# A change to a kernel

A Trainium2 kernel in Tile. Each change is traced through the code before it is run; then its result is given, and at the end why.

## The inputs

From the reference program:

~~~python
kernel_name = 'mk_recurrent_d1_jaxref_r4_b70172'
_drawn_inputs = setup_inputs
def setup_inputs(seed: int=0):
    np.random.seed(seed)
    _w = jnp.asarray
    def _L0_attn_setup():
        import jax, jax.numpy as jnp
        import numpy as np
        NUM_HEADS = 16
        key = jax.random.key(seed)
        ks = jax.random.split(key, 11)
        B, S, D = (4, 256, 256)
        M = 128
        hd = D // NUM_HEADS
        s = 0.02
        return {'x': jax.random.normal(ks[0], (B, S, D), jnp.float32), 'Wq': jax.random.normal(ks[1], (D, D), jnp.float32) * s, 'bq': jax.random.normal(ks[2], (D,), jnp.float32) * s, 'Wk': jax.random.normal(ks[3], (D, D), jnp.float32) * s, 'bk': jax.random.normal(ks[4], (D,), jnp.float32) * s, 'Wv': jax.random.normal(ks[5], (D, D), jnp.float32) * s, 'bv': jax.random.normal(ks[6], (D,), jnp.float32) * s, 'Wo': jax.random.normal(ks[7], (D, D), jnp.float32) * s, 'bo': jax.random.normal(ks[8], (D,), jnp.float32) * s, 'rel_k': jax.random.normal(ks[9], (2 * M + 1, hd), jnp.float32), 'rel_v': jax.random.normal(ks[10], (2 * M + 1, hd), jnp.float32)}
    _L0_attn_in = _L0_attn_setup()
    def _L0_ffn_setup():
        import jax, jax.numpy as jnp
        import numpy as np
        D = 256
        H = 1024
        E = 8
        B, N = (2, 512)
        key = jax.random.key(seed)
        ks = jax.random.split(key, 5)
        x = jax.random.normal(ks[0], (B, N, D), dtype=jnp.float32)
        W1 = jax.random.normal(ks[1], (E, D, H), dtype=jnp.float32) / np.sqrt(D)
        W2 = jax.random.normal(ks[2], (E, H, D), dtype=jnp.float32) / np.sqrt(H)
        Wg = jax.random.normal(ks[3], (D, E), dtype=jnp.float32) / np.sqrt(D)
        bg = jax.random.normal(ks[4], (E,), dtype=jnp.float32) * 0.01
        return {'x': x, 'W1': W1, 'W2': W2, 'Wg': Wg, 'bg': bg}
    _L0_ffn_in = _L0_ffn_setup()
    _d = {'L0_attn_x': _L0_attn_in['x'], 'L0_attn_Wq': _L0_attn_in['Wq'], 'L0_attn_bq': _L0_attn_in['bq'], 'L0_attn_Wk': _L0_attn_in['Wk'], 'L0_attn_bk': _L0_attn_in['bk'], 'L0_attn_Wv': _L0_attn_in['Wv'], 'L0_attn_bv': _L0_attn_in['bv'], 'L0_attn_Wo': _L0_attn_in['Wo'], 'L0_attn_bo': _L0_attn_in['bo'], 'L0_attn_rel_k': _L0_attn_in['rel_k'], 'L0_attn_rel_v': _L0_attn_in['rel_v'], 'L0_ffn_W1': _L0_ffn_in['W1'], 'L0_ffn_W2': _L0_ffn_in['W2'], 'L0_ffn_Wg': _L0_ffn_in['Wg'], 'L0_ffn_bg': _L0_ffn_in['bg']}
    _x0 = _d['L0_attn_x']
    _d['L0_attn_x'] = jax.random.normal(jax.random.fold_in(jax.random.key(seed), 1), (2, 2048, 256), dtype=_x0.dtype)
    del _x0
    return _d
def setup_inputs(seed=0):
    import zlib
    import numpy as np
    out = dict(_drawn_inputs(seed))
    spreads = {}
    factors = {'L0_attn_Wq': 4.998,
     'L0_attn_bq': 8.0,
     'L0_attn_Wk': 8.0,
     'L0_attn_bk': 64.0,
     'L0_attn_Wv': 8.0,
     'L0_attn_bv': 25.07,
     'L0_attn_bo': 7.984,
     'L0_attn_rel_k': 4.4,
     'L0_ffn_bg': 7.518}
    for name, (base, spread) in spreads.items():
        noise = np.random.default_rng([zlib.crc32(name.encode()), seed]).standard_normal(out[name].shape)
        drawn = base * np.exp(spread * noise) if base else spread * noise
        out[name] = jnp.asarray(drawn.astype(out[name].dtype))
    for name, factor in factors.items():
        out[name] = (out[name] * factor).astype(out[name].dtype)
    return out
~~~

## The kernel

This version passes the check below. Parts that the changes do not touch are left out, as marked.

~~~python
from contextlib import ExitStack
import concourse.bass as bass
import concourse.tile as tile
from concourse import mybir
from concourse._compat import with_exitstack
from concourse.masks import make_identity
F32 = mybir.dt.float32
I32 = mybir.dt.int32
AF = mybir.ActivationFunctionType
ALU = mybir.AluOpType
AX = mybir.AxisListType
PSUM = bass.MemoryType.PSUM
DRAM = bass.MemoryType.DRAM
P = 128
HEADS = 16
HD = 16
HG = 4
NG = HEADS // HG
ONE = 30
RIGHT = 31
SUM = 16
MASS = 17
VW = MASS + 1
LOW = -3.0e38
GREATEST = 1e20
EPS = 1e-5
TB = 512
TE = 256
@with_exitstack
def attn_moe_gate_kernel(
    ctx: ExitStack,
    tc: tile.TileContext,
    x: bass.AP,
    wq: bass.AP,
    wk: bass.AP,
    wv: bass.AP,
    wo: bass.AP,
    bq: bass.AP,
    bk: bass.AP,
    bv: bass.AP,
    bo: bass.AP,
    relk: bass.AP,
    relk_cols: bass.AP,
    ones_rows: bass.AP,
    relv: bass.AP,
    relv_ends: bass.AP,
    relv_cols: bass.AP,
    w1: bass.AP,
    w2: bass.AP,
    wg: bass.AP,
    bg: bass.AP,
    out: bass.AP,
):
    nc = tc.nc
    B, S, D = x.shape
    T = B * S
    E, _, H = w1.shape
    ND, NH, NT = D // P, H // P, T // P
    NC, NQ = S // P, S // TB
    CB = TB // P
    xf = x.flatten_outer_dims()
# ... lines 62 to 147 stand in the diff
                        lhsT=xnT[:, k, t * P : (t + 1) * P],
                        rhs=wg_t[:, k, :],
# ... lines 150 to 165 stand in the diff
        )
        top = ln1.tile([P, NT, 1], F32, name="top")
        nc.vector.tensor_reduce(top, lg, AX.X, ALU.max)
        key = ln1.tile([P, NT, E], F32, name="key")
        nc.vector.tensor_tensor(key, lg, top.to_broadcast([P, NT, E]), ALU.is_equal)
        nc.vector.tensor_tensor(
            key, key, rank.unsqueeze(1).to_broadcast([P, NT, E]), ALU.mult
        )
        top2 = ln1.tile([P, NT, 1], F32, name="top2")
# ... lines 175 to 193 stand in the diff
        step = 1
        while step < NT:
            nxt = ln1.tile([P, NT, E], F32, name=f"run{step}")
            nc.vector.tensor_copy(nxt[:, :step, :], run[:, :step, :])
            nc.vector.tensor_tensor(nxt[:, step:, :], run[:, step:, :], run[:, : NT - step, :], ALU.add)
            run, step = nxt, step * 2
        ni = ln1.tile([P, E], I32, name="ni")
        nc.vector.tensor_scalar(ni, run[:, NT - 1, :], float(TE - 1), None, ALU.add)
        bits = TE.bit_length() - 1
# ... lines 203 to 216 stand in the diff
        nc.vector.tensor_tensor(at, at, first.unsqueeze(1).to_broadcast([P, NT, E]), ALU.add)
        nc.vector.tensor_tensor(at, at, onehot, ALU.mult)
# ... lines 219 to 229 stand in the diff
            ends.unsqueeze(1).to_broadcast([P, NE, E]),
            begin.unsqueeze(2).to_broadcast([P, NE, E]),
            ALU.is_le,
        )
# ... lines 234 to 456 stand in the diff
        with ExitStack() as own:
            _attention(own, again)
    def _attention(own, again):
        accp = own.enter_context(tc.tile_pool(name="sacc", bufs=1))
        gop = own.enter_context(tc.tile_pool(name="gout", bufs=2))
        gpp = own.enter_context(tc.tile_pool(name="gprod", bufs=1))
        kvp = own.enter_context(tc.tile_pool(name="kv", bufs=2))
        qrp = own.enter_context(tc.tile_pool(name="qr", bufs=2))
        rp = own.enter_context(tc.tile_pool(name="r", bufs=3))
        bandp = own.enter_context(tc.tile_pool(name="band", bufs=2))
        wrtp = own.enter_context(tc.tile_pool(name="wrt", bufs=1))
        smp = own.enter_context(tc.tile_pool(name="small", bufs=2))
        exps = own.enter_context(tc.tile_pool(name="exps", bufs=18))
        finp = own.enter_context(tc.tile_pool(name="fin", bufs=2))
        outp = own.enter_context(tc.tile_pool(name="outp", bufs=2))
        scr = own.enter_context(tc.tile_pool(name="scr", bufs=3, space=DRAM))
        sps = own.enter_context(tc.tile_pool(name="sps", bufs=5, space=PSUM))
        avps = own.enter_context(tc.tile_pool(name="avps", bufs=1, space=PSUM))
        mps = own.enter_context(tc.tile_pool(name="mps", bufs=2, space=PSUM))
        own.enter_context(tc.manual_schedule())
        groups, units, chunks, accs = {}, {}, {}, {}
        def load_q(U):
            G, u = divmod(U, NQ)
            b, g = divmod(G, NG)
            q = q_homes[U % 3]
            t0 = b * S + u * TB
            for j in range(HG):
                h = g * HG + j
                nc.sync.dma_start(
                    out=q[32 * j : 32 * j + HD, :], in_=q_d[h * HD : (h + 1) * HD, t0 : t0 + TB]
                )
                nc.sync.dma_start(
                    out=q[32 * j + ONE : 32 * j + 32, :], in_=qx_d[2 * h : 2 * h + 2, t0 : t0 + TB]
                )
            units[U] = {"G": G, "c0": u * CB, "q": q}
        def load_kv(G):
            b, g = divmod(G, NG)
            kT = k_homes[G % 2]
            for j in range(HG):
                h = g * HG + j
                nc.sync.dma_start(
                    out=kT[32 * j : 32 * j + HD, :],
# ... lines 499 to 505 stand in the diff
            if stage == 0:
                yt = gates[i] = gop.tile([P, CB * D], F32, name="yt")
                for c in range(CB):
                    t = i * CB + c
                    nc.gpsimd.indirect_dma_start(
                        out=yt[:, c * D : (c + 1) * D],
                        out_offset=None,
                        in_=ys_d,
                        in_offset=bass.IndirectOffsetOnAxis(ap=slot[:, t : t + 1], axis=0),
                    )
                return
            yt = gates.pop(i)
            gt = gpp.tile([P, CB * D], F32, name="gt2")
            nc.scalar.activation(gt, yt, AF.Tanh, scale=0.5)
            nc.gpsimd.tensor_scalar(gt, gt, 0.5, 0.5, ALU.mult, ALU.add)
            nc.gpsimd.tensor_tensor(gt, gt, yt, ALU.mult)
            nc.sync.dma_start(out=gate_d[:, i * CB * D : (i + 1) * CB * D], in_=gt)
        def chunk_of(n):
            if n not in chunks:
                un = units[n // CB]
                c = un["c0"] + n % CB
                lo, hi = max(c - 1, 0), min(c + 2, NC)
                far = [(a, True) for a in range(lo)] + [(a, False) for a in range(hi, NC)]
                chunks[n] = {
                    "un": un, "gr": groups[un["G"]], "c": c, "i": n % CB, "lo": lo, "hi": hi,
                    "f0": lo - c + 1, "f1": hi - c + 1, "far": far,
                }
            return chunks[n]
        def off_band(n):
            ch = chunk_of(n)
            q, kT, i = ch["un"]["q"], ch["gr"]["kT"], ch["i"]
            banks = -(-len(ch["far"]) // CB)
            most = smp.tile([P, HG, CB], F32, name="most")
            for s in range(banks):
                keys = ch["far"][s * CB : (s + 1) * CB]
                for j in range(HG):
                    ps = sps.tile([P, TB], F32, name="sp")
                    to = 0
                    for left in (True, False):
                        these = [a for a, side in keys if side == left]
                        if these:
                            rows, w = RIGHT if left else RIGHT + 1, len(these) * P
                            nc.tensor.matmul(
                                ps[:, to : to + w],
                                lhsT=q[32 * j : 32 * j + rows, chunk(i)],
                                rhs=kT[32 * j : 32 * j + rows, these[0] * P : these[0] * P + w],
                                start=True,
# ... lines 553 to 556 left out
            nc.vector.tensor_reduce(stat[:, n, :, 1:2], most[:, :, :banks], AX.X, ALU.max)
        def rel_scores(n, j):
# ... lines 559 to 562 left out
            ps = sps.tile([P, TB], F32, name="sp")
# ... lines 564 to 591 left out
        def band_scores(n, j):
# ... lines 593 to 603 left out
            def drain():
                r = ch["r"][:, j, f0 * P : f1 * P]
                nc.vector.tensor_tensor_reduce(
# ... lines 607 to 609 left out
                    scale=1.0,
# ... lines 611 to 622 left out
        def band_weights(n, heads):
            ch = chunk_of(n)
            r, f0, f1 = ch["r"], ch["f0"], ch["f1"]
            for j in heads:
                nc.scalar.activation(
# ... lines 628 to 630 left out
                    bias=shifts[n % (2 * CB)][:, j, ONE : ONE + 1],
# ... lines 632 to 652 left out
        def turn_band(n, part):
# ... lines 654 to 664 left out
            dst = ch["wt"][:, part * HG : (part + 1) * HG, :]
            nc.vector.tensor_copy(dst, ps)
            if part == nf - 1 and f1 == 3:
                ch["wm"] = bandp.tile([P, HG, P], F32, name="wm")
                nc.gpsimd.affine_select(
                    out=ch["wm"],
                    in_=ch["wt"][:, : HG * nf, :].rearrange("p (j f) q -> p j f q", f=nf)[:, :, nf - 1, :],
                    compare_op=ALU.is_ge,
                    fill=0.0,
                    base=0,
                    pattern=[[0, HG], [-1, P]],
                    channel_multiplier=1,
                )
        def turn_rel(n, pair):
# ... lines 679 to 685 left out
            dst = ch["wrt"][:, 2 * pair : 2 * pair + 2, :, :]
# ... lines 687 to 690 left out
        def band_values(n):
# ... lines 692 to 697 left out
            def add(lhsT, rhs, start=False, stop=False):
# ... lines 699 to 715 left out
        def far_tiles(U):
            c0 = units[U]["c0"]
            tiles = [[(kc, 0, TB, RIGHT, 0)] for kc in range(0, c0 - 1)]
# ... lines 719 to 728 left out
        def far_scores(U, tile_, j, exs):
            un = units[U]
            q, kT = un["q"], groups[un["G"]]["kT"]
# ... lines 732 to 745 left out
        def far_values(U, piece, exs):
# ... lines 747 to 749 left out
            cols = MASS if rows == RIGHT else VW
# ... lines 751 to 766 left out
        def finish(U, stage):
            un = units[U]
            o, c0 = un["o"], un["c0"]
            b, g = divmod(un["G"], NG)
            if stage == 0:
# ... lines 772 to 779 left out
                eng = nc.vector if U == NU - 1 else nc.gpsimd
# ... lines 781 to 784 left out
            if g == NG - 1 and stage < 2:
                t0 = b * NC + c0 + 2 * stage
# ... lines 787 to 790 left out
                xt = outp.tile([P, 2, D], F32, name="xo")
# ... lines 792 to 821 left out
            gt, xt = un["ends", stage - 2]
            eng = nc.vector if U == NU - 1 else nc.gpsimd
# ... lines 824 to 863 left out
        while n < NCH or values or any(queues) or n <= NCH + 2 * CB + 1:
            U, i = divmod(n, CB)
            G, m = divmod(n, NC)
            live = n < NCH
            if i == 0 and 0 < U <= NU:
                tiles = far_tiles(U - 1)
# ... lines 870 to 911 left out
            for k in range(steps):
                drains, filled = [], []
# ... lines 914 to 923 left out
                filled = []
# ... lines 925 to 927 left out
                drains = [what(*args) for _, _, what, args, _ in filled]
# ... lines 929 to 939 left out
                for kind, j, _, args, last in filled:
                    if kind == 0 and len(args[3]) == HG and not args[3].get("given"):
                        Uv, t, _, exs = args
                        exs["given"] = True
                        pieces = list(halves(t))
# ... lines 945 to 948 left out
    with (
        tc.tile_pool(name="flag", bufs=1) as fp,
        tc.tile_pool(name="flagps", bufs=1, space=PSUM) as fps,
# ... lines 952 to 958 left out
        ps = fps.tile([P, 1], F32, name="count")
        nc.tensor.matmul(ps, lhsT=every, rhs=least, start=True, stop=True)
# ... lines 961 to 970 left out
def _layout(i):
    import numpy as np
    a = {k[3:]: np.asarray(v) for k, v in i.items()}
    D = a["attn_x"].shape[-1]
    ones_rows = np.zeros((HG, 32), a["attn_bk"].dtype)
# ... lines 976 to 978 left out
    relk = np.zeros((HG, 32, ext.shape[0]), rk.dtype)
    relk[:, :HD, :] = ext.T
    cols = np.zeros((HG, 32, 2), rv.dtype)
# ... lines 982 to 993 left out
        "relk_cols": np.tile(rk[[0, -1]].T, (P // HD, 1)),
# ... lines 995 to 1008 left out
    arrays, args = {}, {}
# ... lines 1010 to 1012 left out
        args[name] = nc.dram_tensor(
            f"in_{name}_dram", a.shape, mybir.dt.from_np(a.dtype), kind="ExternalInput"
        ).ap()
# ... lines 1016 to 1020 left out
~~~

## The check

Each version is built for the chip and then run in the instruction-level simulator with its race detector on. The run must end, and the outputs must be finite and agree with the reference within bounds. A version can fail by a data race, a semaphore race, a deadlock, NaN or inf, wrong values, a read of memory that it has not written, or a refusal by the build. The simulator fills memory that was never written with NaN and refuses most reads of bytes that still belong to an earlier tile. Tile gives a tile its slot at its first write; tiles of one tag take their slots in the order in which the code first writes them, while other ready work may be reordered; a deadlock over slots is found when the kernel is built.

## Change 1, to the kernel above

~~~diff
--- before.py
+++ after.py
@@ -62,86 +62,153 @@
     of = out.flatten_outer_dims()
     const = ctx.enter_context(tc.tile_pool(name="const", bufs=1))
     dram = ctx.enter_context(tc.tile_pool(name="dram", bufs=1, space=DRAM))
-    ident = const.tile([P, P], F32, name="ident")
-    make_identity(nc, ident)
-    eps_t = const.tile([P, 1], F32, name="eps_t")
-    nc.vector.memset(eps_t, EPS)
-    wg_t = const.tile([P, ND, E], F32, name="wg_t")
-    nc.sync.dma_start(out=wg_t, in_=wg.rearrange("(k p) e -> p k e", p=P))
-    bg_t = const.tile([P, E], F32, name="bg_t")
-    nc.sync.dma_start(out=bg_t, in_=bg.partition_broadcast(P))
-    rank = const.tile([P, E], F32, name="rank")
-    for e in range(E):
-        nc.vector.memset(rank[:, e : e + 1], float(E - e))
+    NE = T // TE + E - 1
+    NUSE = NE - 4
+    AE = TE // P
+    NB = NE * AE
+    NCH = B * NG * NC
+    NU = NCH // CB
+    NI = T // TB
+    xn_d = dram.tile([T, D], F32, name="xn_d")
+    gate_d = dram.tile([P, NT * D], F32, name="gate_d")
+    ys_d = dram.tile([NE * TE, D], F32, name="ys_d")
+    q_d = dram.tile([D, T], F32, name="q_d")
+    qx_d = dram.tile([2 * HEADS, T], F32, name="qx_d")
+    k_d = dram.tile([D, T], F32, name="k_d")
+    v_d = dram.tile([NI * P, NG * CB * HG * VW], F32, name="v_d")
+    qr_d = [dram.tile([P, HG * TB], F32, name=f"qr_d{n}") for n in range(3)]
     def load(name, shape, src, pool=const):
         t = pool.tile(shape, F32, name=name)
         nc.gpsimd.dma_start(out=t, in_=src)
         return t
+    ident = const.tile([P, P], F32, name="ident")
+    eps_t = const.tile([P, 1], F32, name="eps_t")
+    wg_t = const.tile([P, ND, E], F32, name="wg_t")
+    bg_t = const.tile([P, E], F32, name="bg_t")
+    rank = const.tile([P, E], F32, name="rank")
     rve = const.tile([P, 2, HD], F32, name="rve")
-    NE = T // TE + E - 1
-    NUSE = NE - 4
-    AE = TE // P
-    gate_d = dram.tile([P, NT * D], F32, name="gate_d")
-    xs_d = dram.tile([NE * TE, D], F32, name="xs_d")
-    ys_d = dram.tile([NE * TE, D], F32, name="ys_d")
-    q_d = dram.tile([D, T], F32, name="q_d")
-    qx_d = dram.tile([2 * HEADS, T], F32, name="qx_d")
-    k_d = dram.tile([D, T], F32, name="k_d")
-    v_d = dram.tile([B * NG * P, NC * HG * VW], F32, name="v_d")
     slot = const.tile([P, NT], I32, name="slot")
+    token = const.tile([P, NB], I32, name="token")
     expert = const.tile([P, NE], I32, name="expert")
     filled = const.tile([P, 1], I32, name="filled")
-    with (
-        tc.tile_pool(name="ln", bufs=6) as lnp,
-        tc.tile_pool(name="ln1", bufs=1) as ln1,
-        tc.tile_pool(name="proj", bufs=2) as prp,
-        tc.tile_pool(name="lnps", bufs=3, space=PSUM) as lnps,
-        tc.tile_pool(name="lgps", bufs=1, space=PSUM) as lgps,
-        tc.tile_pool(name="pps", bufs=4, space=PSUM) as pps,
-    ):
+    vdiff = const.tile([P, 1], F32, name="vdiff")
+    rel0 = const.tile([P, 1], F32, name="rel0")
+    q_homes = [const.tile([P, TB], F32, name=f"qh{n}") for n in range(3)]
+    k_homes = [const.tile([P, S], F32, name=f"kT{n}") for n in range(2)]
+    stat = const.tile([P, NCH, HG, 2], F32, name="stat")
+    sums = const.tile([P, NU, CB, HG], F32, name="sums")
+    zeros = const.tile([P, HG, P], F32, name="zeros")
+    mass = const.tile([P, 32], F32, name="mass")
+    shifts = [const.tile([P, HG, 32], F32, name=f"shift{n}") for n in range(2 * CB)]
+    feeding = ExitStack()
+    feed = feeding.enter_context(tc.tile_pool(name="feed", bufs=2, side="right"))
+    def get_weights(i, pool):
+        e = nc.sync.value_load(expert[0:1, i : i + 1], min_val=0, max_val=E - 1)
+        w1_t = pool.tile([P, ND, H], F32, name="w1_t")
+        nc.sync.dma_start(
+            out=w1_t, in_=w1[bass.ds(e, 1), :, :].rearrange("o (k p) h -> p (o k) h", p=P)
+        )
+        w2_t = pool.tile([P, NH, D], F32, name="w2_t")
+        nc.sync.dma_start(
+            out=w2_t, in_=w2[bass.ds(e, 1), :, :].rearrange("o (k p) d -> p (o k) d", p=P)
+        )
+        return w1_t, w2_t
+    def get_tokens(i, pool):
+        xs = pool.tile([P, AE, D], F32, name="xs")
+        for a in range(AE):
+            n = i * AE + a
+            nc.gpsimd.indirect_dma_start(
+                out=xs[:, a, :],
+                out_offset=None,
+                in_=xn_d,
+                in_offset=bass.IndirectOffsetOnAxis(ap=token[:, n : n + 1], axis=0),
+            )
+        return xs
+    with ExitStack() as own:
+        ln1 = own.enter_context(tc.tile_pool(name="ln1", bufs=1))
+        prp = own.enter_context(tc.tile_pool(name="proj", bufs=2))
+        lnps = own.enter_context(tc.tile_pool(name="lnps", bufs=3, space=PSUM))
+        lgps = own.enter_context(tc.tile_pool(name="lgps", bufs=1, space=PSUM))
+        pps = own.enter_context(tc.tile_pool(name="pps", bufs=4, space=PSUM))
+        lnx = own.enter_context(ExitStack())
+        lnp = lnx.enter_context(tc.tile_pool(name="ln", bufs=4))
+        xtp = lnx.enter_context(tc.tile_pool(name="xt", bufs=6))
+        order = own.enter_context(ExitStack())
+        order.enter_context(tc.manual_schedule())
+        xts = {}
+        def get_x(i):
+            xts[i] = xtp.tile([P, CB, D], F32, name="xt")
+            if i == 0:
+                for c in range(CB):
+                    eng = nc.scalar if c % 2 else nc.sync
+                    eng.dma_start(out=xts[i][:, c, :], in_=xf[c * P : (c + 1) * P, :])
+                return
+            nc.sync.dma_start(
+                out=xts[i], in_=xf[i * TB : (i + 1) * TB, :].rearrange("(c p) d -> p c d", p=P)
+            )
+        for i in range(6):
+            get_x(i)
+            if i == 0:
+                nc.scalar.dma_start(out=wg_t, in_=wg.rearrange("(k p) e -> p k e", p=P))
+                nc.scalar.dma_start(out=bg_t, in_=bg.partition_broadcast(P))
+        make_identity(nc, ident)
+        nc.vector.memset(eps_t, EPS)
+        for e in range(E):
+            nc.vector.memset(rank[:, e : e + 1], float(E - e))
         wq_t = load("wq_t", [P, ND, D], wq.rearrange("(k p) m -> p k m", p=P), ln1)
+        bq_t = load("bq_t", [P, ND], bq, ln1)
         wk_t = load("wk_t", [P, ND, D], wk.rearrange("(k p) m -> p k m", p=P), ln1)
+        bk_t = load("bk_t", [P, ND], bk, ln1)
+        rkc = load("rkc", [P, 2], relk_cols, ln1)
         wv_t = load("wv_t", [P, ND, D], wv.rearrange("(k p) m -> p k m", p=P), ln1)
-        bq_t = load("bq_t", [P, ND], bq, ln1)
-        bk_t = load("bk_t", [P, ND], bk, ln1)
         bvl = load("bvl", [P, HEADS, HD], bv.partition_broadcast(P), ln1)
-        rkc = load("rkc", [P, 2], relk_cols, ln1)
         nc.gpsimd.dma_start(out=rve, in_=relv_ends.partition_broadcast(P))
         xnT = ln1.tile([P, ND, T], F32, name="xnT")
-        xn = ln1.tile([P, NT, D], F32, name="xn")
         plog = lgps.tile([P, NT, E], F32, name="plog")
-        for i in range(T // TB):
-            xt = lnp.tile([P, CB, D], F32, name="xt")
-            nc.sync.dma_start(
-                out=xt, in_=xf[i * TB : (i + 1) * TB, :].rearrange("(c p) d -> p c d", p=P)
-            )
+        before = ln1.tile([P, P], F32, name="before")
+        ones = ln1.tile([P, P], F32, name="ones")
+        begin = ln1.tile([P, NE], F32, name="begin")
+        place = ln1.tile([P, P], I32, name="place")
+        placef = ln1.tile([P, P], F32, name="placef")
+        number = ln1.tile([P, NT], I32, name="number")
+        numberf = ln1.tile([P, NT], F32, name="numberf")
+        right = ln1.tile([P, HEADS], F32, name="right")
+        zq = ln1.tile([HEADS, TB], F32, name="zq")
+        vts = [ln1.tile([P, NG, CB, HG, VW], F32, name=f"vt{n}") for n in range(2)]
+        first = ln1.tile([P, E], F32, name="first")
+        stats = {}
+        def take_stats(i):
             st = lnp.tile([P, CB, 6], F32, name="st")
             mv = lnp.tile([P, CB, 2], F32, name="mv")
             for c in range(CB):
-                nc.vector.bn_stats(out=st[:, c, :], in_=xt[:, c, :])
+                nc.vector.bn_stats(out=st[:, c, :], in_=xts[i][:, c, :])
                 nc.vector.bn_aggr(out=mv[:, c, :], in_=st[:, c, :])
             sd = lnp.tile([P, CB], F32, name="sd")
             nc.scalar.activation(sd, mv[:, :, 1], AF.Sqrt, bias=eps_t)
+            stats[i] = mv, sd
+        def normalise(i):
+            mv, sd = stats.pop(i)
+            xt = xts.pop(i)
             rs = lnp.tile([P, CB], F32, name="rs")
             nc.vector.reciprocal(rs, sd)
+            xn = lnp.tile([P, CB, D], F32, name="xn")
             for c in range(CB):
                 nc.vector.tensor_scalar(
-                    xn[:, i * CB + c, :],
-                    xt[:, c, :],
-                    mv[:, c, 0:1],
-                    rs[:, c : c + 1],
-                    ALU.subtract,
-                    ALU.mult,
-                )
+                    xn[:, c, :], xt[:, c, :], mv[:, c, 0:1], rs[:, c : c + 1],
+                    ALU.subtract, ALU.mult,
+                )
+            nc.sync.dma_start(
+                out=xn_d[i * TB : (i + 1) * TB, :].rearrange("(c p) d -> p c d", p=P), in_=xn
+            )
             for k in range(ND):
                 ps = lnps.tile([P, CB, P], F32, name="tps")
                 for c in range(CB):
-                    nc.tensor.transpose(ps[:, c, :], xn[:, i * CB + c, k * P : (k + 1) * P], ident)
+                    nc.tensor.transpose(ps[:, c, :], xn[:, c, k * P : (k + 1) * P], ident)
                 nc.scalar.copy(
                     xnT[:, k, i * TB : (i + 1) * TB], ps.rearrange("p c q -> p (c q)")
                 )
-            for c in range(CB):
-                t = i * CB + c
+        def logits(i):
+            for t in range(i * CB, (i + 1) * CB):
                 for k in range(ND):
                     nc.tensor.matmul(
                         plog[:, t, :],
@@ -150,16 +217,114 @@
                         start=(k == 0),
                         stop=(k == ND - 1),
                     )
-        zrow = ln1.tile([P, 2, D], F32, name="zrow")
-        nc.gpsimd.memset(zrow, 0.0)
-        for i in range(NE * TE // (2 * P)):
-            nc.sync.dma_start(
-                out=xs_d[i * 2 * P : (i + 1) * 2 * P, :].rearrange("(a p) d -> p a d", p=P), in_=zrow
-            )
-        for i in range(NUSE * TE // (2 * P), NE * TE // (2 * P)):
-            nc.sync.dma_start(
-                out=ys_d[i * 2 * P : (i + 1) * 2 * P, :].rearrange("(a p) d -> p a d", p=P), in_=zrow
-            )
+        qx_heads = qx_d.rearrange("(h two) t -> h two t", two=2)
+        rights, qs = [], {}
+        def project(i, w, a, bias, scale, dst, name):
+            cols = slice(i * TB, (i + 1) * TB)
+            ps = pps.tile([P, TB], F32, name="pp")
+            for k in range(ND):
+                nc.tensor.matmul(
+                    ps,
+                    lhsT=w[:, k, a * P : (a + 1) * P],
+                    rhs=xnT[:, k, cols],
+                    start=(k == 0),
+                    stop=(k == ND - 1),
+                )
+            t = prp.tile([P, TB], F32, name=name)
+            nc.scalar.activation(t, ps, AF.Identity, bias=bias[:, a : a + 1], scale=scale)
+            nc.sync.dma_start(out=dst[a * P : (a + 1) * P, cols], in_=t)
+            return t
+        def queries(i, a):
+            qs[i, a] = project(i, wq_t, a, bq_t, HD**-0.5, q_d, f"q{a}")
+        def keys(i, a):
+            project(i, wk_t, a, bk_t, 1.0, k_d, f"k{a}")
+        def right_rows(i):
+            cols = slice(i * TB, (i + 1) * TB)
+            ps = pps.tile([HEADS, TB], F32, name="pp")
+            for a in range(ND):
+                nc.tensor.matmul(
+                    ps, lhsT=rights[a], rhs=qs.pop((i, a)), start=(a == 0), stop=(a == ND - 1)
+                )
+            rt = prp.tile([HEADS, TB], F32, name="rt")
+            nc.scalar.copy(rt, ps)
+            nc.sync.dma_start(out=qx_heads[:, 1, cols], in_=rt)
+            nc.sync.dma_start(out=qx_heads[:, 0, cols], in_=zq)
+        def values_of(i, half):
+            vt = vts[i % 2]
+            ps = pps.tile([P, 2, HEADS, HD], F32, name="pp")
+            for c in range(2):
+                t0 = i * TB + (2 * half + c) * P
+                for k in range(ND):
+                    nc.tensor.matmul(
+                        ps[:, c, :, :],
+                        lhsT=xnT[:, k, t0 : t0 + P],
+                        rhs=wv_t[:, k, :],
+                        start=(k == 0),
+                        stop=(k == ND - 1),
+                    )
+            for c in range(2):
+                nc.vector.tensor_tensor(
+                    vt[:, :, 2 * half + c, :, :HD],
+                    ps[:, c, :, :].rearrange("p (g j) x -> p g j x", j=HG),
+                    bvl.rearrange("p (g j) x -> p g j x", j=HG),
+                    ALU.add,
+                )
+            if half == 1:
+                nc.sync.dma_start(
+                    out=v_d[i * P : (i + 1) * P, :], in_=vt.rearrange("p g c j x -> p (g c j x)")
+                )
+        pieces = []
+        for i in range(NI):
+            pieces += [(queries, i, 0), (queries, i, 1), (keys, i, 0), (keys, i, 1)]
+            pieces += [(right_rows, i), (values_of, i, 0), (values_of, i, 1)]
+        def work_pieces(n):
+            for what, *args in pieces[:n]:
+                what(*args)
+            del pieces[:n]
+        take_stats(0)
+        for i in range(NI):
+            if i + 6 < NI:
+                get_x(i + 6)
+            if i + 1 < NI:
+                take_stats(i + 1)
+            normalise(i)
+            if i == 0:
+                nc.vector.tensor_scalar(bq_t, bq_t, HD**-0.5, None, ALU.mult)
+                nc.vector.tensor_scalar(bk_t, bk_t, rkc[:, 0:1], None, ALU.add)
+                nc.vector.tensor_tensor(
+                    right, rkc[:, 1:2].to_broadcast([P, HEADS]),
+                    rkc[:, 0:1].to_broadcast([P, HEADS]), ALU.subtract,
+                )
+                for a in range(ND):
+                    r = ln1.tile([P, HEADS], F32, name=f"right{a}")
+                    nc.gpsimd.affine_select(
+                        out=r, in_=right, compare_op=ALU.is_ge, fill=0.0, base=a * P,
+                        pattern=[[-HD, HEADS]], channel_multiplier=1,
+                    )
+                    nc.gpsimd.affine_select(
+                        out=r, in_=r, compare_op=ALU.is_ge, fill=0.0, base=HD - 1 - a * P,
+                        pattern=[[HD, HEADS]], channel_multiplier=-1,
+                    )
+                    rights.append(r)
+                nc.gpsimd.memset(before, 1.0)
+                nc.gpsimd.affine_select(
+                    out=before, in_=before, compare_op=ALU.is_ge, fill=0.0, base=-1,
+                    pattern=[[1, P]], channel_multiplier=-1,
+                )
+                nc.gpsimd.memset(ones, 1.0)
+                nc.gpsimd.memset(zq, 0.0)
+                nc.gpsimd.iota(
+                    begin, pattern=[[TE, NE]], base=0, channel_multiplier=0,
+                    allow_small_or_imprecise_dtypes=True,
+                )
+                nc.gpsimd.iota(place, pattern=[[1, P]], base=0, channel_multiplier=0)
+                nc.gpsimd.iota(number, pattern=[[P, NT]], base=0, channel_multiplier=1)
+            if i > 0:
+                logits(i - 1)
+                work_pieces(1)
+        logits(NI - 1)
+        work_pieces(1)
+        lnx.close()
         lg = ln1.tile([P, NT, E], F32, name="lg")
         nc.vector.tensor_tensor(
             lg, plog, bg_t.unsqueeze(1).to_broadcast([P, NT, E]), ALU.add
@@ -175,19 +340,13 @@
         nc.vector.tensor_reduce(top2, key, AX.X, ALU.max)
         onehot = ln1.tile([P, NT, E], F32, name="onehot")
         nc.vector.tensor_tensor(onehot, key, top2.to_broadcast([P, NT, E]), ALU.is_equal)
-        before = ln1.tile([P, P], F32, name="before")
-        nc.gpsimd.memset(before, 1.0)
-        nc.gpsimd.affine_select(
-            out=before, in_=before, compare_op=ALU.is_ge, fill=0.0, base=-1,
-            pattern=[[1, P]], channel_multiplier=-1,
-        )
-        ones = ln1.tile([P, P], F32, name="ones")
-        nc.gpsimd.memset(ones, 1.0)
+        work_pieces(2)
         flat = onehot.rearrange("p t e -> p (t e)")
         pr = lnps.tile([P, NT, E], F32, name="tps")
         nc.tensor.matmul(pr.rearrange("p t e -> p (t e)"), lhsT=before, rhs=flat, start=True, stop=True)
         pt = lnps.tile([P, NT, E], F32, name="tps")
         nc.tensor.matmul(pt.rearrange("p t e -> p (t e)"), lhsT=ones, rhs=flat, start=True, stop=True)
+        work_pieces(8)
         tot = ln1.tile([P, NT, E], F32, name="tot")
         nc.vector.tensor_copy(tot, pt)
         run = tot
@@ -203,14 +362,12 @@
         nc.vector.tensor_scalar(ni, ni, bits, bits, ALU.arith_shift_right, ALU.logical_shift_left)
         ends = ln1.tile([P, E], F32, name="ends")
         nc.vector.tensor_copy(ends, ni)
-        first = ln1.tile([P, E], F32, name="first")
         nc.vector.memset(first[:, 0:1], 0.0)
         for e in range(1, E):
             nc.vector.tensor_copy(first[:, e : e + 1], ends[:, e - 1 : e])
             nc.vector.tensor_tensor(
                 ends[:, e : e + 1], ends[:, e : e + 1], ends[:, e - 1 : e], ALU.add
             )
-        nc.vector.tensor_copy(filled, ends[:, E - 1 : E])
         at = ln1.tile([P, NT, E], F32, name="at")
         nc.vector.tensor_tensor(at, run, tot, ALU.subtract)
         nc.vector.tensor_tensor(at, pr, at, ALU.add)
@@ -219,11 +376,37 @@
         slotf = ln1.tile([P, NT, 1], F32, name="slotf")
         nc.vector.tensor_reduce(slotf, at, AX.X, ALU.add)
         nc.vector.tensor_copy(slot, slotf[:, :, 0])
-        begin = ln1.tile([P, NE], F32, name="begin")
-        nc.gpsimd.iota(
-            begin, pattern=[[TE, NE]], base=0, channel_multiplier=0,
-            allow_small_or_imprecise_dtypes=True,
+        tables = own.enter_context(tc.tile_pool(name="tables", bufs=1))
+        nc.vector.tensor_copy(placef, place)
+        nc.vector.tensor_copy(numberf, number)
+        half = ln1.tile([P, NT], I32, name="half")
+        blockf = ln1.tile([P, NT, 1], F32, name="blockf")
+        nc.vector.tensor_scalar(half, slot, 7, None, ALU.arith_shift_right)
+        nc.vector.tensor_copy(blockf[:, :, 0], half)
+        spot = ln1.tile([P, NT, 1], F32, name="spot")
+        nc.vector.tensor_scalar(half, half, 7, None, ALU.logical_shift_left)
+        nc.vector.tensor_tensor(half, slot, half, ALU.subtract)
+        nc.vector.tensor_copy(spot[:, :, 0], half)
+        inblock = tables.tile([P, NT, NB], F32, name="inblock")
+        nc.vector.tensor_tensor(
+            inblock,
+            placef[:, :NB].unsqueeze(1).to_broadcast([P, NT, NB]),
+            blockf.to_broadcast([P, NT, NB]),
+            ALU.is_equal,
         )
+        nc.vector.tensor_tensor(
+            inblock, inblock, numberf.unsqueeze(2).to_broadcast([P, NT, NB]), ALU.mult
+        )
+        atplace = tables.tile([P, NT, P], F32, name="atplace")
+        ptok = lnps.tile([P, NB], F32, name="tps")
+        for i in range(NI):
+            ts = slice(i * CB, (i + 1) * CB)
+            nc.vector.tensor_tensor(
+                atplace[:, ts, :],
+                placef.unsqueeze(1).to_broadcast([P, CB, P]),
+                spot[:, ts, :].to_broadcast([P, CB, P]),
+                ALU.is_equal,
+            )
         over = ln1.tile([P, NE, E], F32, name="over")
         nc.vector.tensor_tensor(
             over,
@@ -234,223 +417,125 @@
         expf = ln1.tile([P, NE, 1], F32, name="expf")
         nc.vector.tensor_reduce(expf, over, AX.X, ALU.add)
         nc.vector.tensor_scalar(expert, expf[:, :, 0], float(E - 1), None, ALU.min)
-        scattered = []
+        nc.vector.tensor_copy(filled, ends[:, E - 1 : E])
         for t in range(NT):
-            put = nc.gpsimd.indirect_dma_start(
-                out=xs_d,
-                out_offset=bass.IndirectOffsetOnAxis(ap=slot[:, t : t + 1], axis=0),
-                in_=xn[:, t, :],
-                in_offset=None,
-            ).ins
-            if scattered:
-                tc.declare_no_dep(put, scattered[-1], reason="slots differ")
-            scattered.append(put)
-        nc.vector.tensor_scalar(bq_t, bq_t, HD**-0.5, None, ALU.mult)
-        nc.vector.tensor_scalar(bk_t, bk_t, rkc[:, 0:1], None, ALU.add)
+            nc.tensor.matmul(
+                ptok, lhsT=atplace[:, t, :], rhs=inblock[:, t, :], start=(t == 0),
+                stop=(t == NT - 1),
+            )
+        nc.vector.tensor_copy(token, ptok)
         nc.vector.tensor_tensor(
             bvl, bvl, rve[:, 0:1, :].to_broadcast([P, HEADS, HD]), ALU.add
         )
-        right = ln1.tile([P, HEADS], F32, name="right")
-        nc.vector.tensor_tensor(
-            right, rkc[:, 1:2].to_broadcast([P, HEADS]), rkc[:, 0:1].to_broadcast([P, HEADS]),
-            ALU.subtract,
-        )
-        rights = []
-        for a in range(ND):
-            r = ln1.tile([P, HEADS], F32, name=f"right{a}")
-            nc.gpsimd.affine_select(
-                out=r, in_=right, compare_op=ALU.is_ge, fill=0.0, base=a * P,
-                pattern=[[-HD, HEADS]], channel_multiplier=1,
-            )
-            nc.gpsimd.affine_select(
-                out=r, in_=r, compare_op=ALU.is_ge, fill=0.0, base=HD - 1 - a * P,
-                pattern=[[HD, HEADS]], channel_multiplier=-1,
-            )
-            rights.append(r)
-        zq = ln1.tile([HEADS, TB], F32, name="zq")
-        nc.gpsimd.memset(zq, 0.0)
-        qx_heads = qx_d.rearrange("(h two) t -> h two t", two=2)
-        vts = []
-        for n in range(2):
-            vt = ln1.tile([P, CB, HEADS, VW], F32, name=f"vt{n}")
+        for vt in vts:
             nc.gpsimd.memset(vt, 1.0)
-            vts.append(vt)
-        for i in range(T // TB):
-            cols = slice(i * TB, (i + 1) * TB)
-            def project(w, a, bias, scale, dst, name):
-                ps = pps.tile([P, TB], F32, name="pp")
-                for k in range(ND):
-                    nc.tensor.matmul(
-                        ps,
-                        lhsT=w[:, k, a * P : (a + 1) * P],
-                        rhs=xnT[:, k, cols],
-                        start=(k == 0),
-                        stop=(k == ND - 1),
-                    )
-                t = prp.tile([P, TB], F32, name=name)
-                nc.scalar.activation(t, ps, AF.Identity, bias=bias[:, a : a + 1], scale=scale)
-                nc.sync.dma_start(out=dst[a * P : (a + 1) * P, cols], in_=t)
-                return t
-            qs = [project(wq_t, a, bq_t, HD**-0.5, q_d, f"q{a}") for a in range(ND)]
-            ps = pps.tile([HEADS, TB], F32, name="pp")
-            for a in range(ND):
-                nc.tensor.matmul(ps, lhsT=rights[a], rhs=qs[a], start=(a == 0), stop=(a == ND - 1))
-            rt = prp.tile([HEADS, TB], F32, name="rt")
-            nc.scalar.copy(rt, ps)
-            nc.sync.dma_start(out=qx_heads[:, 1, cols], in_=rt)
-            nc.sync.dma_start(out=qx_heads[:, 0, cols], in_=zq)
-            for a in range(ND):
-                project(wk_t, a, bk_t, 1.0, k_d, f"k{a}")
-            vt = vts[i % 2]
-            for half in range(2):
-                ps = pps.tile([P, 2, HEADS, HD], F32, name="pp")
-                for c in range(2):
-                    t0 = i * TB + (2 * half + c) * P
-                    for k in range(ND):
-                        nc.tensor.matmul(
-                            ps[:, c, :, :],
-                            lhsT=xnT[:, k, t0 : t0 + P],
-                            rhs=wv_t[:, k, :],
-                            start=(k == 0),
-                            stop=(k == ND - 1),
-                        )
-                nc.vector.tensor_tensor(
-                    vt[:, 2 * half : 2 * half + 2, :, :HD],
-                    ps,
-                    bvl.unsqueeze(1).to_broadcast([P, 2, HEADS, HD]),
-                    ALU.add,
-                )
-            b, c0 = divmod(i * CB, NC)
-            for g in range(NG):
-                G = b * NG + g
-                nc.sync.dma_start(
-                    out=v_d[G * P : (G + 1) * P, c0 * HG * VW : (c0 + CB) * HG * VW].rearrange(
-                        "p (c j x) -> p c j x", c=CB, j=HG
-                    ),
-                    in_=vt[:, :, g * HG : (g + 1) * HG, :],
-                )
-    wo_t = load("wo_t", [P, NG, D], wo.rearrange("(g p) m -> p g m", p=P))
-    bo_t = load("bo_t", [P, D], bo.partition_broadcast(P))
-    relk_t = load("relk_t", [P, TB], relk)
-    rvd = load("rvd", [P, 2, HD], relv.rearrange("(a p) d -> p a d", p=P))
-    rvc = load("rvc", [P, 2], relv_cols)
-    ones_r = load("ones_r", [P, 1], ones_rows)
-    vdiff = const.tile([P, 1], F32, name="vdiff")
-    nc.vector.tensor_tensor(vdiff, rvc[:, 1:2], rvc[:, 0:1], ALU.subtract)
-    with (
-        tc.tile_pool(name="setup", bufs=1) as sup,
-        tc.tile_pool(name="setupps", bufs=2, space=PSUM) as supps,
-    ):
-        into = sup.tile([P, HG, 32], F32, name="into")
+        inputs = [get_tokens(i, feed) for i in range(2)]
+        weights = [get_weights(i, feed) for i in range(2)]
+        wo_t = load("wo_t", [P, NG, D], wo.rearrange("(g p) m -> p g m", p=P))
+        bo_t = load("bo_t", [P, D], bo.partition_broadcast(P))
+        relk_t = load("relk_t", [P, TB], relk)
+        rvd = load("rvd", [P, 2, HD], relv.rearrange("(a p) d -> p a d", p=P))
+        rvc = load("rvc", [P, 2], relv_cols)
+        ones_r = load("ones_r", [P, 1], ones_rows)
+        nc.gpsimd.memset(zeros, 0.0)
+        into = tables.tile([P, HG, 32], F32, name="into")
         nc.gpsimd.memset(into, 0.0)
+        for t in q_homes:
+            nc.gpsimd.memset(t, 0.0)
+        nc.gpsimd.memset(stat, LOW)
+        nc.gpsimd.memset(mass, 0.0)
+        nc.gpsimd.memset(mass[:, MASS : MASS + 1], 1.0)
+        for z in shifts:
+            nc.gpsimd.memset(z, 0.0)
+        work_pieces(len(pieces) - 3)
+        nc.vector.tensor_tensor(vdiff, rvc[:, 1:2], rvc[:, 0:1], ALU.subtract)
         for j in range(HG):
             nc.vector.tensor_copy(
                 into[32 * j : 32 * j + 32, j, MASS : MASS + 1], vdiff[32 * j : 32 * j + 32, :]
             )
         for g in range(NG):
-            ps = supps.tile([P, D], F32, name="so")
+            ps = lnps.tile([P, D], F32, name="tps")
             nc.tensor.matmul(
                 ps, lhsT=into.rearrange("p j i -> p (j i)"), rhs=wo_t[:, g, :], start=True, stop=True
             )
             nc.vector.tensor_tensor(wo_t[:, g, :], ps, wo_t[:, g, :], ALU.add)
-    rel0 = const.tile([P, 1], F32, name="rel0")
-    nc.vector.tensor_copy(rel0, relk_t[:, 0:1])
-    nc.vector.tensor_scalar(relk_t, relk_t, rel0, None, ALU.subtract)
-    nc.vector.tensor_tensor(rvd, rvd, rve[:, 0:1, :].to_broadcast([P, 2, HD]), ALU.subtract)
-    q_homes, k_homes = [], []
-    for n in range(3):
-        t = const.tile([P, TB], F32, name=f"q{n}")
-        nc.gpsimd.memset(t, 0.0)
-        q_homes.append(t)
-    for n in range(2):
-        t = const.tile([P, S], F32, name=f"kT{n}")
-        nc.vector.tensor_copy(t, ones_r.to_broadcast([P, S]))
-        k_homes.append(t)
-    NCH = B * NG * NC
-    NU = NCH // CB
-    stat = const.tile([P, NCH, HG, 2], F32, name="stat")
-    nc.gpsimd.memset(stat, LOW)
-    sums = const.tile([P, NU, CB, HG], F32, name="sums")
-    zeros = const.tile([P, HG, P], F32, name="zeros")
-    nc.gpsimd.memset(zeros, 0.0)
-    mass = const.tile([P, 32], F32, name="mass")
-    nc.gpsimd.memset(mass, 0.0)
-    nc.gpsimd.memset(mass[:, MASS : MASS + 1], 1.0)
-    shifts = []
-    for n in range(2 * CB):
-        z = const.tile([P, HG, 32], F32, name=f"shift{n}")
-        nc.gpsimd.memset(z, 0.0)
-        shifts.append(z)
-    qr_d = []
-    for n in range(3):
-        z = dram.tile([P, HG * TB], F32, name=f"qr_d{n}")
-        nc.sync.dma_start(out=z.rearrange("p (j r) -> p j r", r=TB)[:, :, :P], in_=zeros)
-        qr_d.append(z)
-    after = mybir.DependencyInfo(mybir.DependencyClass.Sync, mybir.DependencyReason.DATA)
-    def work(tiles):
-        with ExitStack() as own:
-            _work(own, tiles)
-    def _work(own, tiles):
-        wep = own.enter_context(tc.tile_pool(name="wexp", bufs=2))
-        hidp = own.enter_context(tc.tile_pool(name="hid", bufs=2))
-        xps = own.enter_context(tc.tile_pool(name="xps", bufs=2, space=PSUM))
-        hps = own.enter_context(tc.tile_pool(name="hps", bufs=4, space=PSUM))
-        yps = own.enter_context(tc.tile_pool(name="yps", bufs=2, space=PSUM))
-        for i in tiles:
-            e = nc.sync.value_load(expert[0:1, i : i + 1], min_val=0, max_val=E - 1)
-            w1_t = wep.tile([P, ND, H], F32, name="w1_t")
+        nc.vector.tensor_copy(rel0, relk_t[:, 0:1])
+        nc.vector.tensor_scalar(relk_t, relk_t, rel0, None, ALU.subtract)
+        nc.vector.tensor_tensor(rvd, rvd, rve[:, 0:1, :].to_broadcast([P, 2, HD]), ALU.subtract)
+        work_pieces(len(pieces))
+        for z in qr_d:
+            nc.sync.dma_start(out=z.rearrange("p (j r) -> p j r", r=TB)[:, :, :P], in_=zeros)
+        for i in range(NUSE, NE):
             nc.sync.dma_start(
-                out=w1_t, in_=w1[bass.ds(e, 1), :, :].rearrange("o (k p) h -> p (o k) h", p=P)
-            )
-            w2_t = wep.tile([P, NH, D], F32, name="w2_t")
-            nc.sync.dma_start(
-                out=w2_t, in_=w2[bass.ds(e, 1), :, :].rearrange("o (k p) d -> p (o k) d", p=P)
-            )
-            rows_i = slice(i * TE, (i + 1) * TE)
-            xs = hidp.tile([P, AE, D], F32, name="xs")
-            get = nc.scalar.dma_start(
-                out=xs, in_=xs_d[rows_i, :].rearrange("(a p) d -> p a d", p=P)
-            ).ins
-            for put in scattered:
-                tc.add_manual_dep(get, put.name, after, reason="xs_d")
-            ps = xps.tile([P, ND, TE], F32, name="xp")
-            for k in range(ND):
+                out=ys_d[i * TE : (i + 1) * TE, :].rearrange("(a p) d -> p a d", p=P),
+                in_=zeros.rearrange("p j q -> p (j q)").rearrange("p (a d) -> p a d", d=D),
+            )
+        for t in k_homes:
+            nc.vector.tensor_copy(t, ones_r.to_broadcast([P, S]))
+    def work(tiles, weights, inputs, feed):
+        with (
+            tc.tile_pool(name="hid", bufs=2, reuse_waits="tile") as hidp,
+            tc.tile_pool(name="xps", bufs=2, space=PSUM) as xps,
+            tc.tile_pool(name="hps", bufs=4, space=PSUM) as hps,
+            tc.tile_pool(name="yps", bufs=2, space=PSUM) as yps,
+            tc.manual_schedule(),
+        ):
+            def turn(xs):
+                ps = xps.tile([P, ND, TE], F32, name="xp")
+                for k in range(ND):
+                    for a in range(AE):
+                        nc.tensor.transpose(
+                            ps[:, k, a * P : (a + 1) * P], xs[:, a, k * P : (k + 1) * P], ident
+                        )
+                xsT = hidp.tile([P, ND, TE], F32, name="xsT")
+                nc.vector.tensor_copy(xsT, ps)
+                return xsT
+            if not inputs:
+                inputs = [get_tokens(i, feed) for i in tiles[:2]]
+                weights = [get_weights(i, feed) for i in tiles[:2]]
+            xsT = turn(inputs.pop(0))
+            for n, i in enumerate(tiles):
+                w1_t, w2_t = weights.pop(0)
+                hT = hidp.tile([P, NH, TE], F32, name="hT")
+                for h in range(0, NH, 2):
+                    ps = hps.tile([P, 2, TE], F32, name="hp")
+                    for m in range(2):
+                        for k in range(ND):
+                            nc.tensor.matmul(
+                                ps[:, m, :],
+                                lhsT=w1_t[:, k, (h + m) * P : (h + m + 1) * P],
+                                rhs=xsT[:, k, :],
+                                start=(k == 0),
+                                stop=(k == ND - 1),
+                            )
+                    nc.scalar.activation(hT[:, h : h + 2, :], ps, AF.Gelu_apprx_tanh)
+                if inputs:
+                    xsT = turn(inputs.pop(0))
+                if n + 2 < len(tiles):
+                    inputs.append(get_tokens(tiles[n + 2], feed))
+                yp = yps.tile([P, AE, D], F32, name="yp")
                 for a in range(AE):
-                    nc.tensor.transpose(
-                        ps[:, k, a * P : (a + 1) * P], xs[:, a, k * P : (k + 1) * P], ident
-                    )
-            xsT = hidp.tile([P, ND, TE], F32, name="xsT")
-            nc.vector.tensor_copy(xsT, ps)
-            hT = hidp.tile([P, NH, TE], F32, name="hT")
-            for h in range(0, NH, 2):
-                ps = hps.tile([P, 2, TE], F32, name="hp")
-                for n in range(2):
-                    for k in range(ND):
+                    for h in range(NH):
                         nc.tensor.matmul(
-                            ps[:, n, :],
-                            lhsT=w1_t[:, k, (h + n) * P : (h + n + 1) * P],
-                            rhs=xsT[:, k, :],
-                            start=(k == 0),
-                            stop=(k == ND - 1),
+                            yp[:, a, :],
+                            lhsT=hT[:, h, a * P : (a + 1) * P],
+                            rhs=w2_t[:, h, :],
+                            start=(h == 0),
+                            stop=(h == NH - 1),
                         )
-                nc.scalar.activation(hT[:, h : h + 2, :], ps, AF.Gelu_apprx_tanh)
-            yp = yps.tile([P, AE, D], F32, name="yp")
-            for a in range(AE):
-                for h in range(NH):
-                    nc.tensor.matmul(
-                        yp[:, a, :],
-                        lhsT=hT[:, h, a * P : (a + 1) * P],
-                        rhs=w2_t[:, h, :],
-                        start=(h == 0),
-                        stop=(h == NH - 1),
-                    )
-            ys = hidp.tile([P, AE, D], F32, name="ys")
-            nc.vector.tensor_copy(ys, yp)
-            nc.scalar.dma_start(out=ys_d[rows_i, :].rearrange("(a p) d -> p a d", p=P), in_=ys)
-    work(range(NUSE))
+                if n + 2 < len(tiles):
+                    weights.append(get_weights(tiles[n + 2], feed))
+                ys = hidp.tile([P, AE, D], F32, name="ys")
+                nc.vector.tensor_copy(ys, yp)
+                nc.scalar.dma_start(
+                    out=ys_d[i * TE : (i + 1) * TE, :].rearrange("(a p) d -> p a d", p=P), in_=ys
+                )
+    work(list(range(NUSE)), weights, inputs, feed)
+    feeding.close()
     slots = nc.values_load(filled[0:1, 0:1], min_val=T, max_val=NE * TE)
     with tc.If(slots > NUSE * TE):
-        work(range(NUSE, NE))
+        with tc.tile_pool(name="feed2", bufs=2) as feed2:
+            work(list(range(NUSE, NE)), [], [], feed2)
     def chunk(c):
         return slice(c * P, (c + 1) * P)
     def attention(again):
@@ -499,7 +584,13 @@
                     in_=k_d[h * HD : (h + 1) * HD, b * S : (b + 1) * S],
                 )
             v = kvp.tile([P, NC, HG, VW], F32, name="v")
-            nc.sync.dma_start(out=v.rearrange("p c j x -> p (c j x)"), in_=v_d[G * P : (G + 1) * P, :])
+            w = CB * HG * VW
+            for i in range(NQ):
+                n = b * NQ + i
+                nc.sync.dma_start(
+                    out=v[:, i * CB : (i + 1) * CB, :, :].rearrange("p c j x -> p (c j x)"),
+                    in_=v_d[n * P : (n + 1) * P, g * w : (g + 1) * w],
+                )
             groups[G] = {"kT": kT, "v": v}
         gates = {}
         def gate(i, stage):
~~~

### Trace

1. Hunks in order.
- Setup: DRAM `xn_d` replaces `xs_d`, and `v_d` becomes `[NI * P, NG * CB * HG * VW]`. Const tiles are declared early, and a right-side `feed` pool (bufs 2) is added with `get_weights` and `get_tokens`.
- Layer norm: pools `ln` 4, `xt` 6, `ln1` 1 and `proj` 2, with PSUM lnps 3, lgps 1 and pps 4, under `tc.manual_schedule()`. The projection work is cut into `pieces`, issued by `work_pieces`.
- Routing: the iotas move early, the tables `inblock` and `atplace` and a matmul into `ptok` give `token`, and the scatter goes.
- Late setup: the bvl add, the memset of `vts`, the gathers, the weights and the const fills.
- `work`: tokens and weights are prefetched.
- `load_kv`: v is read in NQ parts.

2. Sizes. B=2, S=2048, D=256, T=4096, NT=32, NI=8, NC=16, NQ=4, NG=4. NE=16+7=23, NUSE=19, NB=46, NCH=128, NU=32.

3. PSUM in the first phase: lnps 3 + lgps 1 + pps 4 = 8 banks. `plog` is 32·8·4 = 1024 B, `tps` at most 2048 B, `pp` 2·256·4 = 2048 B. In `work`: 2+4+2 = 8, and `xp`, `hp` and `yp` are 2048 B each. Both fit.

4. SBUF at the first phase's peak, before `lnx.close()`.
- const: the small tiles, including ident, slot, token, expert and rve, are 1312. The q homes 6144, k homes 16384, stat 4096, sums 2048, zeros 2048, mass 128, shifts 4096, wo 4096, bo 1024, relk 2048, and rvd with rvc and ones_r 192. These come to 43616.
- ln1: weights 6144, biases and rkc 96, bvl 1024, xnT 32768, before and ones 1024, begin 96, place pair 1024, number pair 256, right 64, zq 2048, vts 9216, first and rights 160, ten [P,NT,E] tiles 10240, the remaining small ones 832, over and expf 832. Total 65824.
- feed: 2·(8192+8192+2048) = 36864. proj: 10·2048 = 20480. ln: 4·(4096+192) = 17152. xt: 24576.
- The sum is 208512 B against about 208 KiB. It fits by about 4,300 B. The tables pool (about 5.9+16+0.5 KiB) later takes the space of ln and xt (41 KiB).

5. Can `get_x(i + 6)` stall? At i=0, tile 6 of tag xt needs the slot of tile 0, whose readers in `normalise(0)` come later in the text. The DMA is on sync. The readers are VectorE `tensor_scalar` instructions, whose inputs come from tile 0's own load, `mv` and `rs`, and none waits on a later sync instruction. The sync queue stands until VectorE has finished with xt 0, and then goes on. With order kept per engine there is no cycle. Whether the builder demands more is not visible, so a small risk stays open.

6. Identity and constants. `make_identity`, `eps_t` and `rank` are written before `take_stats(0)`. `bq_t` scaling, the `bk_t` add and `rights` stand in the i=0 trip, and the first piece is issued at i=1. The queries, keys and right rows thus find their operands ready, and `zq` is also filled at i=0.

7. Which pieces run when? Each i contributes seven: queries 0, queries 1, keys 0, keys 1, right_rows, values 0, values 1. The loop calls `work_pieces(1)` only for i=1..7:
- i=1: queries(0,0). i=2: queries(0,1). i=3: keys(0,0). i=4: keys(0,1).
- i=5: right_rows(0). i=6: values_of(0,0). i=7: values_of(0,1).
After the loop one more piece, then `work_pieces(2)`, then `work_pieces(8)`: 7+1+2+8 = 18. Pieces 7..13 are all of i=1, and 14..17 are queries and keys of i=2. So `values_of` has run in full for i=0 and i=1 by then.

8. Who writes the operands of `values_of` before that? `vt = vts[i % 2]` has shape [P, NG, CB, HG, VW] with VW=18. The writes are to `vt[:, :, 2 * half + c, :, :HD]`, columns 0..15. Columns SUM=16 and MASS=17 are written only by `for vt in vts: nc.gpsimd.memset(vt, 1.0)`. That line follows the `token` copy, after all 18 pieces. No earlier line writes them, and the tiles are declared only by `ln1.tile(...)`.

9. Does anything read those columns early? In `values_of(0, 1)`, `half == 1` issues `nc.sync.dma_start(out=v_d[i * P : (i + 1) * P, :], in_=vt.rearrange(...))`, which is the whole tile, columns 16 and 17 included. For i=0 it reads vts[0], and for i=1 vts[1], both never written there. `ln1` is a bufs=1 pool opened after const on memory that nothing used before. Could the memset be hoisted ahead? It is later in the program text, so it is a write after that read, and Tile's dependency holds it behind the DMA. The block is under manual_schedule as well. The read of unwritten bytes is certain on every schedule.

10. A second effect of the same order: `bvl` gets its `rve[:, 0:1, :]` add only just before the memset. The value rows of i=0 and i=1 (tokens 0..1023) leave without this bias, so they would be wrong even if the two columns were right. From i=2 on, `values_of` stands after both lines and is sound.

11. Where do the columns go? `load_kv` reads `v_d[n * P : (n + 1) * P, g * w : (g + 1) * w]` with w = 4·4·18 = 288 and n = b·4+i. For b=0, i=0 and 1 it takes exactly those rows, so the NaN fill would be the SUM and MASS columns of the attention weights and reach the outputs. No later write repairs v_d rows 0..255, since each i is issued once.

12. `v_d` layout otherwise: a row holds g c j x = 4·288 = 1152 elements, the same as `NG * CB * HG * VW`. The slices agree.

13. Token table: `half` is slot>>7 (block 0..45), and `spot` is slot minus the block start. `ptok` sums one-hot products in fp32, at most 4095. Unfilled places give token 0, a row within xn_d, so the gather is in bounds. TensorE writes PSUM and VectorE reads it: legal. `xn_d` is fully written by the eight normalise trips, and the read through the tracked DRAM tile comes later.

14. `work` prefetch: `xs` for n+2 is first written after `turn` of n+1, when two slots are held by tiles already consumed. The weights for n+2 come after the second matmuls of n. No slot cycle appears. `ys_d` rows NUSE..NE are zeroed from `zeros`, which is memset earlier.

15. Weighing. Step 9 is certain and is met in the first phase, ahead of the missing bias in step 10 and of the attention in step 11. The stall in step 5 is only possible. The forecast is a failure at the store of `vts[0]` to `v_d`, a read of never-written columns 16 and 17. The same fault could instead be reported as NaN.

Verdict before the run: it reads memory that it has not written, or goes out of bounds (chance of passing: 4 in 100).

### Result

The version read memory that it had not written, or went out of bounds.

~~~text
RuntimeError: Attempt to read data for sbuf tensor vt0_181 (id: 58) accessed memory that's partially uninitialized
~~~

## Trying a fix

Steps 8 and 9 found it: `vt0_181` is `vts[0]`, and "partially uninitialized" fits its columns 16 and 17 at the `v_d` store. The late `bvl` add of step 10 is the same slip. Both must precede `values_of(0, 0)`; the i=0 setup trip supplies that.

~~~diff
--- before.py
+++ after.py
@@ -314,4 +314,9 @@
                 nc.gpsimd.memset(ones, 1.0)
                 nc.gpsimd.memset(zq, 0.0)
+                for vt in vts:
+                    nc.gpsimd.memset(vt, 1.0)
+                nc.vector.tensor_tensor(
+                    bvl, bvl, rve[:, 0:1, :].to_broadcast([P, HEADS, HD]), ALU.add
+                )
                 nc.gpsimd.iota(
                     begin, pattern=[[TE, NE]], base=0, channel_multiplier=0,
@@ -425,9 +430,4 @@
             )
         nc.vector.tensor_copy(token, ptok)
-        nc.vector.tensor_tensor(
-            bvl, bvl, rve[:, 0:1, :].to_broadcast([P, HEADS, HD]), ALU.add
-        )
-        for vt in vts:
-            nc.gpsimd.memset(vt, 1.0)
         inputs = [get_tokens(i, feed) for i in range(2)]
         weights = [get_weights(i, feed) for i in range(2)]
~~~

At i=0 both tiles get 1.0 everywhere and `bvl` gets its bias, six trips before `values_of(0, 0)` at i=6. The loads of `bvl` and `rve` are issued before the loop, so no wait turns back, and no tile is added, so space stays the same. The routing table, the gathers and the reordered `work` come after the old stop and have not yet run to the end; a second fault there is the main risk. Chance of passing: 80 in 100.

The patched version passed the check.

The pass confirms the cause and that the later code holds in the check; the patched version was not run on a chip. The patch cures the fault and keeps the early pieces. It gives up some freedom: VectorE's first trip now also waits for the `bvl` and `rve` loads, where any place after those loads and before `work_pieces(1)` at i=6 would do for the add. Neither move was tested alone.

## Why change 1 failed

The checker's rule decides the case: a store that reads bytes that were never written is refused, and a store of a whole tile reads all its columns, whichever of them the producer fills. Before the change the memset of `vts` and the `bvl` add both stood ahead of the projection loop, so no store could come first. A chip would be harmed too: nothing in the code sets those columns before the store, and the value rows of i=0 and 1 leave without the `rve` term (not run).

The trace in hindsight. The forecast was right, by the right cause: steps 7 to 9 decided it. At least one number is false. Step 4: "about 5.9+16+0.5 KiB"; `inblock` is 32·46·4 = 5888 B, which is 5.75 KiB. The verdict does not depend on it. Step 10's second fault, the late `bvl` add, is real by the code and absent from the patched version, but no run showed it alone. Since the patched version keeps the `get_x(i + 6)` order and the pools, its pass closes step 5's doubt and the space sum for the checker. Step 11 calls the two columns those of the attention weights; `load_kv` reads them into the value tile `v`. Its path from `v_d` to the outputs rests partly on left-out lines of the attention.

To carry over. When work is cut into pieces and issued earlier among other code, count which piece first runs at each call and check that every constant fill and bias update it reads, including columns that the piece itself never writes, is issued before it.
